# A change to a kernel

A Trainium2 kernel in raw Bass. Each change is traced through the code before it is run; then its result is given, and at the end why.

## The inputs

The reference program's inputs, by name, type and shape:

~~~text
x: float32 [16, 64, 256]
ctx_2048: float32 [16, 64, 256]
mask_BxS2_bk0: bool [16, 64]
L0_attn_Wq: float32 [256, 256]
L0_attn_Wk: float32 [256, 256]
L0_attn_Wv: float32 [256, 256]
L0_attn_Wo: float32 [256, 256]
L0_ffn_w_router: float32 [8, 256]
L0_ffn_wg: float32 [8, 640, 256]
L0_ffn_wu: float32 [8, 640, 256]
L0_ffn_wd: float32 [8, 256, 640]
L0_ffn_sg: float32 [2, 640, 256]
L0_ffn_su: float32 [2, 640, 256]
L0_ffn_sd: float32 [2, 256, 640]
L1_attn_Wq: float32 [256, 256]
L1_attn_Wk: float32 [256, 64]
L1_attn_Wv: float32 [256, 64]
L1_attn_Wo: float32 [256, 256]
L1_attn_lam: float32 [16]
L1_ffn_router_w: float32 [16, 256]
L1_ffn_expert_bias: float32 [16]
L1_ffn_gate_proj: float32 [16, 256, 224]
L1_ffn_up_proj: float32 [16, 256, 224]
L1_ffn_down_proj: float32 [16, 224, 256]
~~~

## The kernel

This version passes the check below. Parts that the changes do not touch are left out, as marked.

~~~python
from contextlib import ExitStack
import numpy as np
import concourse.bass as bass
from concourse import mybir
F32 = mybir.dt.float32
F32R = mybir.dt.float32r
BF16 = mybir.dt.bfloat16
U8 = mybir.dt.uint8
ALU = mybir.AluOpType
ACT = mybir.ActivationFunctionType
AX = mybir.AxisListType.X
P = 128
BATCH, SEQ, D = 16, 64, 256
TOKENS = BATCH * SEQ
TILES = TOKENS // P
# ... lines 16 to 20 left out
KV = 4
JP = 2
# ... lines 23 to 28 left out
E1, I1, TOP1 = 16, 224, 4
# ... lines 30 to 36 left out
MORE1 = (TOKENS * TOP1 - E1) // P
BLOCKS1 = FIXED1 + MORE1
REGION1 = TOKENS // P
SPARE1 = E1 * REGION1
# ... lines 41 to 46 stand in the diff
K_ALL = 621
R_BLK, R_UP, R_ALL = 0, 48, 176
A_QK, A_V, A_O, A_R = 0, 512, 768, 1024
A_ALL = 1032
W_QK, W_V, W_O, W_R = 0, 320, 384, 640
W_ALL = 656
def end_program(nc, semaphores):
    nc.clear_and_free_semaphores(semaphores)
# ... lines 55 to 57 left out
        self.eng, self.sem, self.per_round = eng, sem, per_round
    def start(self, i, n=0):
        self.base, self.n = i * self.per_round, n
    def done(self, ins):
        ins.then_inc(self.sem, 1)
        self.n += 1
    def wait(self):
        self.eng.wait_ge(self.sem, self.base + self.n)
    def end(self):
        assert self.n == self.per_round, (self.n, self.per_round)
def bc(ap, axis, n):
    ap = ap.unsqueeze(axis)
    shape = list(ap.shape)
    shape[axis] = n
    return ap.broadcast_to(shape)
def decoder_kernel(nc, x, consts, routing, w_attn0, ctx_rows, ctx_cols, ctx_lhs, blank_values, mask, w_shared0, w_routed0, w_attn1, lam, bias1, w_ffn1,
                   out, ctx_dram, blank_ctx, rows0_dram, y0_dram, rows1_dram, y1_dram):
    with ExitStack() as whole:
        X = whole.enter_context(nc.sbuf_tensor("X", [P, TILES, D], F32))
        K = whole.enter_context(nc.sbuf_tensor("K", [P, K_ALL], F32))
        KR = whole.enter_context(nc.sbuf_tensor("KR", [P, R_ALL], F32))
        ps = whole.enter_context(nc.psum_tensor("ps", [P, 8, 512], F32))
        dest0 = whole.enter_context(nc.sbuf_tensor("dest0", [P, TOP0, TILES], mybir.dt.int32))
        wk0 = whole.enter_context(nc.sbuf_tensor("wk0", [P, TOP0, TILES], F32))
        with nc.sbuf_tensor("XN", [P, TILES, D], F32) as XN, \
                nc.sbuf_tensor("xh", [P, C, TOKENS], F32R) as xh, \
                nc.sbuf_tensor("xl", [P, C, TOKENS], F32R) as xl, \
                nc.sbuf_tensor("logits0", [P, TILES, E0], F32) as logits0, ExitStack() as early:
            raw0 = [early.enter_context(nc.sbuf_tensor(f"raw0{n}", [P, WC0], F32)) for n in range(W_SLOTS0)]
            w0_loaded = [nc.alloc_semaphore(f"w0_loaded{n}") for n in range(W_SLOTS0)]
            attention0(nc, x, consts, routing, w_attn0, ctx_rows, ctx_cols, mask, X, XN, xh, xl, K, KR, ps, logits0, rows0_dram,
                       rows1_dram, w_shared0, raw0, w0_loaded)
            routed_experts(nc, "f0", w_shared0, w_routed0, rows0_dram, y0_dram, X, XN, xh, xl, K, KR, ps, logits0, dest0, wk0,
                           raw0, w0_loaded, ctx_rows, ctx_dram, blank_ctx)
        eb1 = whole.enter_context(nc.sbuf_tensor("eb1", [P, MORE1], mybir.dt.int32))
        rb1 = whole.enter_context(nc.sbuf_tensor("rb1", [P, MORE1], mybir.dt.int32))
# ... lines 94 to 102 stand in the diff
    semaphores = []
    with ctx:
        def sb(name, shape, dt=F32):
            return ctx.enter_context(nc.sbuf_tensor("a_" + name, shape, dt))
        def slots(name, shape, dt=F32):
            return [sb(f"{name}{s}", shape, dt) for s in range(2)]
        def sem(name):
            semaphores.append(nc.alloc_semaphore("a_" + name))
            return semaphores[-1]
        W = sb("W", [P, C, A_ALL])
        idb = sb("idb", [P, P], BF16)
        causal = sb("causal", [P, SEQ], BF16)
# ... lines 115 to 120 left out
        blank = sb("blank", [P, REGION1, ROW1])
# ... lines 122 to 142 left out
        xs = slots("xs", [P, P])
# ... lines 144 to 147 left out
        x_loaded = [sem(f"x_loaded{h}") for h in range(2)]
        w_loaded = sem("w_loaded")
# ... lines 150 to 197 left out
        block = ctx.enter_context(nc.Block())
        ident = K[:, K_ID:K_ID + P]
# ... lines 200 to 202 left out
        def bank(s, n):
# ... lines 204 to 207 left out
        def _(sp):
            sp.dma_start(K[:], consts).then_inc(k_loaded, 16)
            sp.dma_start(X[:, 0:2], x[:, 0:2]).then_inc(x_loaded[0], 16)
            sp.dma_start(W[:], w_attn).then_inc(w_loaded, 16)
            sp.dma_start(X[:, 2:TILES], x[:, 2:TILES]).then_inc(x_loaded[1], 16)
            sp.dma_start(KR[:], routing).then_inc(mask_loaded, 16)
# ... lines 214 to 221 left out
            sp.dma_start(rows_dram.rearrange("(b p) d -> p b d", p=P), bc(empty[:], 1, BLOCKS0)).then_inc(rows_cleared, 16)
# ... lines 223 to 226 left out
            sp.dma_start(rows1_dram[SPARE1], blank[:, 0]).then_inc(regions_cleared, 16)
# ... lines 228 to 239 left out
        def _(pool):
# ... lines 241 to 243 left out
            nc.gpsimd.memset(blank[:, :, D + E1:ROW1], 2 * FAR).then_inc(blank_set, 1)
# ... lines 245 to 280 left out
        def _(dve):
            step = Steps(dve, dve_step, 0)
            step.start(0)
            def set_masks():
                nc.vector.tensor_copy(idb[:], ident)
                nc.vector.tensor_copy(causal[:], K[:, K_CAUSAL:K_CAUSAL + SEQ]).then_inc(causal_set, 1)
# ... lines 287 to 301 left out
            def take(t):
                if t is None:
                    return
                if t == 0:
                    dve.wait_ge(k_loaded, 16)
                    dve.wait_ge(x_loaded[0], 16)
                if t == 2:
                    dve.wait_ge(x_loaded[1], 16)
# ... lines 310 to 322 left out
            def place_k(t, c):
# ... lines 324 to 328 left out
                nc.vector.tensor_tensor(
                    Kbd[s][:, c].rearrange("p b (h k) -> p b h k", h=CH), bc(kT[:, c], 2, CH),
                    bc(bc(K[:, K_H16:K_H16 + CH], 1, B2), 3, SEQ), ALU.mult).then_inc(k_placed, 1)
# ... lines 332 to 348 left out
            def add_attention(t):
# ... lines 350 to 352 left out
                nc.vector.tensor_tensor(X[:, t, :], bank(t % 2, 0)[:, 0:D], X[:, t, :], ALU.add).then_inc(x_added, 1)
                dve.wait_ge(x_added, t + 1)
                normalise(t, 1)
            def x_shift(t):
# ... lines 357 to 365 left out
                nc.vector.tensor_reduce(xm[s][:, 0:1], xs[s][:], AX, ALU.max, negate=True).then_inc(x_max_ready, 1)
# ... lines 367 to 406 left out
        def _(act):
            def apply_norm(t, k):
# ... lines 409 to 413 left out
                nc.scalar.activation(to, X[:, t, :], ACT.Identity, bias=shift_by[k][s][:], scale=rstd[k][s][:]).then_inc(xn_ready[k], 1)
# ... lines 415 to 434 left out
            def keep_qT(t):
# ... lines 436 to 439 left out
                nc.scalar.copy(qT[s][:], bank(s, 0)[:, 0:D].rearrange("p (c t) -> p c t", c=C)).then_inc(qT_ready, 1)
# ... lines 441 to 446 left out
            def keep_pT(t, h):
# ... lines 448 to 451 left out
                nc.scalar.copy(PT[s][:, 4 * h:4 * h + 4, :], bank(s, h).rearrange("p (h q) -> p h q", h=4)).then_inc(pT_ready[h], 1)
            def keep_aT(t):
# ... lines 454 to 457 left out
                nc.scalar.copy(aT[s][:], bank(s, 2)[:, 0:D].rearrange("p (c t) -> p c t", c=C)).then_inc(aT_ready, 1)
            def x_exps(t):
# ... lines 460 to 463 left out
                nc.scalar.activation(xs[s][:], xs[s][:], ACT.Exp, bias=xm[s][:, 0:1], accum_out=xm[s][:, 1:2]).then_inc(x_exp_ready, 1)
# ... lines 465 to 501 left out
        def _(pe):
# ... lines 503 to 516 left out
            def project(t):
# ... lines 518 to 520 left out
                if t == 0:
                    pe.wait_ge(w_loaded, 16)
# ... lines 523 to 640 left out
    end_program(nc, semaphores)
def routed_experts(nc, tag, w_shared, w_routed, rows_dram, y_dram, X, XN, xh, xl, K, KR, ps, logits, dest, wk, raw, w_loaded,
                   ctx_rows, ctx_dram, blank_ctx):
    ctx = ExitStack()
    semaphores = list(w_loaded)
# ... lines 646 to 652 left out
    R_SLOTS, X_SLOTS = 3, 6
# ... lines 654 to 660 left out
    with ctx:
        def sb(name, shape, dt=F32):
            return ctx.enter_context(nc.sbuf_tensor(f"{tag}_{name}", shape, dt))
        def sem(name):
            semaphores.append(nc.alloc_semaphore(f"{tag}_{name}"))
            return semaphores[-1]
# ... lines 667 to 681 left out
        after = sb("after", [P, BLOCKS0, E0])
# ... lines 683 to 688 left out
        eb = sb("eb", [P, BLOCKS0], mybir.dt.int32)
# ... lines 690 to 699 left out
        xs = [sb(f"xs{n}", [P, D]) for n in range(X_SLOTS)]
# ... lines 701 to 729 left out
        scattered = sem("scattered")
        rg_loaded = [sem(f"rg_loaded{n}") for n in range(R_SLOTS)]
        rd_loaded = [sem(f"rd_loaded{n}") for n in range(R_SLOTS)]
        xs_loaded = [sem(f"xs_loaded{n}") for n in range(X_SLOTS)]
# ... lines 734 to 753 left out
        def _(sp):
            for j in range(W_SLOTS, SHARED_CHUNKS):
                sp.wait_ge(wh_ready, j - W_SLOTS + 1)
                sp.wait_ge(wl_ready, j - W_SLOTS + 1)
                sp.dma_start(raw[j % W_SLOTS][:], w_shared[j]).then_inc(w_loaded[j % W_SLOTS], 16)
# ... lines 759 to 769 left out
            def load_rows(b):
                if b >= X_SLOTS:
                    sp.wait_ge(x_turned, b - X_SLOTS + 1)
                sp.dma_start(xs[b % X_SLOTS][:], rows_dram[b * P:(b + 1) * P]).then_inc(xs_loaded[b % X_SLOTS], 16)
            def store_block(b):
                sp.wait_ge(y_kept, b + 1)
                sp.dma_start(y_dram[b * P:(b + 1) * P], ys[b % 2][:]).then_inc(y_stored[b % 2], 16)
# ... lines 777 to 780 left out
            sp.wait_ge(scattered, 16 * TILES * TOP0)
            for b in range(X_SLOTS):
                load_rows(b)
            for b in range(BLOCKS0):
# ... lines 785 to 790 left out
                if b == CTX_AT:
                    sp.wait_ge(row_set, 1)
                    for n in range(SB):
                        sp.dma_start(blank_ctx[:, n], row_of[:].bitcast(F32)).then_inc(blank_stored, 16)
                if b == CTX_AT + CTX_PARTS:
                    sp.wait_ge(ctx_high, CTX_PARTS)
                    sp.dma_start(ctx_dram[0].rearrange("t p d -> p t d"), chigh[:].bitcast(F32)).then_inc(ctx_stored, 16)
                    sp.wait_ge(ctx_low, CTX_PARTS)
                    sp.dma_start(ctx_dram[1].rearrange("t p d -> p t d"), craw[:]).then_inc(ctx_stored, 16)
# ... lines 800 to 804 left out
        def _(pool):
            nc.gpsimd.memset(ones[:], 1.0).then_inc(ones_set, 1)
            pool.wait_ge(slots_ready, 1)
            for t in range(TILES):
                for k in range(TOP0):
                    pool.indirect_dma_start(rows_dram, bass.IndirectOffsetOnAxis(ap=dest[:, k, t:t + 1], axis=0), XN[:, t, :], None
                                            ).then_inc(scattered, 16)
        @block.scalar
        def _(act):
            def split(j):
                act.wait_ge(w_loaded[j % W_SLOTS], 16 * (j // W_SLOTS + 1))
# ... lines 816 to 844 left out
            for u in range(RU):
                if u % PER == 0 and CTX_AT <= u // PER < CTX_AT + CTX_PARTS:
                    high_ctx(u // PER - CTX_AT)
                if u == PER:
                    act.wait_ge(row_cleared, 1)
                    nc.scalar.copy(row_of[96:100], bc(K[96:100, K_ONE4:K_ONE4 + G4], 2, D)).then_inc(row_set, 1)
# ... lines 851 to 856 left out
        def _(dve):
# ... lines 858 to 867 left out
            tri = K[:, K_TRI0:K_TRI0 + E0 * E0].rearrange("p (e f) -> p e f", f=E0)
# ... lines 869 to 874 left out
            def compare():
                other, own = bc(scores[:], 2, E0), bc(scores[:], 3, E0)
# ... lines 877 to 1006 left out
            for t in range(TILES):
                dve.wait_ge(turned, t + 1)
                nc.vector.tensor_tensor(X[:, t, :], ps[:, t % 4, 0:D], X[:, t, :], ALU.add).then_inc(x_added, 1)
        @block.tensor
        def _(pe):
# ... lines 1012 to 1070 left out
            def turn_x(b):
                pe.wait_ge(xs_loaded[b % X_SLOTS], 16 * (b // X_SLOTS + 1))
                if b >= 1:
                    pe.wait_ge(x_kept, b)
                for c in range(C):
                    mm = nc.tensor.transpose(ps[:, 6, c * P:(c + 1) * P], xs[b % X_SLOTS][:, c * P:(c + 1) * P], ident)
# ... lines 1077 to 1121 left out
                for c in range(C):
                    part = oT[c][t // 4][:, (t % 4) * P:(t % 4 + 1) * P]
                    mm = nc.tensor.transpose(ps[:, t % 4, c * P:(c + 1) * P], part, ident)
                mm.then_inc(turned, 1)
# ... lines 1126 to 1132 stand in the diff
    BLK = 2 * KV
    SC = (HD // 2) ** -0.5
    XSC = 8.0 ** -0.5
    QROWS, KROWS = 96, 96 + G4
# ... lines 1137 to 1140 left out
    FIRST, RETS, OUT = 3, 5, 7
# ... lines 1142 to 1146 left out
    assert sorted(M_TURN + G_TURN) == list(range(TURNS))
    with ctx:
        def sb(name, shape, dt=F32):
            return ctx.enter_context(nc.sbuf_tensor("b_" + name, shape, dt))
        def slots(name, shape, dt=F32):
            return [sb(f"{name}{s}", shape, dt) for s in range(2)]
        def sem(name):
            semaphores.append(nc.alloc_semaphore("b_" + name))
            return semaphores[-1]
        W = sb("W", [P, C, W_ALL])
        idb = sb("idb", [P, P], BF16)
        sel = sb("sel", [P, SB, 2, 3, 32], F32R)
        causal = sb("causal", [P, SEQ], BF16)
# ... lines 1160 to 1167 left out
        above = sb("above", [P, E1, E1])
        equal = sb("equal", [P, E1, E1])
# ... lines 1170 to 1173 left out
        hit = slots("hit", [P, TOP1, E1])
        slot_at = slots("slot_at", [P, E1])
        destf = slots("destf", [P, TOP1])
        dest = slots("dest", [P, TOP1], mybir.dt.int32)
        row = slots("row", [P, ROW1])
# ... lines 1179 to 1186 left out
        big = sb("big", [P, E1, REGION1 - 1])
        square = sb("square", [P, E1, E1])
        after = sb("after", [P, MORE1, E1])
# ... lines 1190 to 1207 left out
        Kbd = slots("Kbd", [P, BLK, SEQ])
        Vbd = slots("Vbd", [P, B2, 2, 2 * HD])
        mx = slots("mx", [P, UNITS * BLK])
# ... lines 1211 to 1246 left out
        read_cross = sem("read_cross")
# ... lines 1248 to 1285 left out
        compared = sem("compared")
        ranked = sem("ranked")
# ... lines 1288 to 1294 left out
        dest_ready = sem("dest_ready")
        scattered = [sem(f"scattered{s}") for s in range(2)]
        block_step = sem("block_step")
        block = ctx.enter_context(nc.Block())
        ident = K[:, K_ID:K_ID + P]
# ... lines 1300 to 1305 left out
        def _(sp):
            sp.dma_start(W[:], w_attn).then_inc(loaded, 16)
            sp.dma_start(biast[:], bc(bias, 0, P)).then_inc(loaded, 16)
            for jj in range(2):
                sp.dma_start(lamt[jj * SEQ:(jj + 1) * SEQ], bc(lam[jj], 0, SEQ)).then_inc(loaded, 16)
            def load_v(t, s):
                sp.dma_start(vraw[s][:], ctx_lhs[t]).then_inc(ctx_loaded[s], 16)
            def place_ctx(t, s):
                for n, part in enumerate((0, 1, 0)):
                    for g in range(G4):
                        rows = slice(32 * n + 8 * g, 32 * n + 8 * g + 8)
                        src = ctx_dram[part, t].rearrange("(b g r) n -> g r b n", b=SB, g=G4)[g]
                        sp.dma_start(Cx[s][rows, :, g, :].bitcast(F32), src).then_inc(ctx_placed[s], 16)
            sp.wait_ge(gathered[0], 16 * TOP0)
            for s in range(2):
                sp.dma_start(Cx[s][:].bitcast(F32), blank_ctx).then_inc(cx_blank[s], 16)
                sp.dma_start(VT[s][:], blank_values).then_inc(vt_blank[s], 16)
# ... lines 1323 to 1329 left out
                    load_v(i * 2 + s, s)
                    sp.wait_ge(ret_ready, i * 2 + s - 1)
                    place_ctx(i * 2 + s, s)
            for n in range(W_SLOTS1):
# ... lines 1334 to 1339 stand in the diff
            step.start(0)
            nc.gpsimd.memset(half[:], -0.5)
            nc.gpsimd.memset(ones[:], 1.0).then_inc(ones_set, 1)
            def gather(t):
                for k in range(TOP0):
                    pool.indirect_dma_start(yg[t][k][:], None, y_dram, bass.IndirectOffsetOnAxis(ap=y_dest[:, k, t:t + 1], axis=0)
# ... lines 1346 to 1380 left out
            def normalise_diff(t, b):
                if t is None:
                    return
                s, u = t % 2, slice(b * JP, (b + 1) * JP)
                pool.wait_ge(relu_ready, t * B2 + b + 1)
                pool.wait_ge(dsum_ready, t * B2 + b + 1)
# ... lines 1387 to 1393 stand in the diff
                step.done(nc.gpsimd.tensor_tensor(equal[:], equal[:], tri, ALU.mult))
                step.wait()
                nc.gpsimd.tensor_tensor(above[:], above[:], equal[:], ALU.add).then_inc(ranked, 1)
            def scatter(t):
# ... lines 1398 to 1400 left out
                pool.wait_ge(dest_ready, t + 1)
                for k in range(TOP1):
                    pool.indirect_dma_start(rows_dram.rearrange("b p d -> (b p) d"),
                                            bass.IndirectOffsetOnAxis(ap=dest[t % 2][:, k:k + 1], axis=0), row[t % 2][:], None
                                            ).then_inc(scattered[t % 2], 16)
# ... lines 1406 to 1433 left out
        def _(dve):
# ... lines 1435 to 1437 left out
            def set_masks():
                nc.vector.tensor_copy(idb[:], ident)
                nc.vector.tensor_copy(causal[:], K[:, K_CAUSAL:K_CAUSAL + SEQ]).then_inc(mask_set, 1)
            def set_selectors():
# ... lines 1442 to 1446 left out
                nc.vector.tensor_copy(upper[:], KR[:, R_UP:R_UP + P])
# ... lines 1448 to 1451 left out
            def add_rows(t):
                dve.wait_ge(gathered[t], 16 * TOP0)
                for k in range(TOP0):
                    ins = nc.vector.scalar_tensor_tensor(out=X[:, t, :], in0=yg[t][k][:], scalar=wk[:, k, t:t + 1], in1=X[:, t, :],
# ... lines 1456 to 1466 left out
            def take(t):
                if t is not None:
                    dve.wait_ge(rows_added, t + 1)
                    normalise(X[:, t, :], t % 2, 0)
            def rope(t):
# ... lines 1472 to 1476 left out
                nc.vector.tensor_tensor(qk[s][:].rearrange("p (h d) -> p h d", d=HD), src.rearrange("p (h d) -> p h d", d=HD),
                                        bc(K[:, K_COS1:K_COS1 + HD], 1, HEADS + KV), ALU.mult)
                q4 = src.rearrange("p (h e d) -> p h e d", e=2, d=HD // 2)
                sin = bc(K[:, K_SIN1:K_SIN1 + HD], 1, HEADS + KV).rearrange("p h (e d) -> p h e d", e=2)
                r4 = rot[s][:].rearrange("p (h e d) -> p h e d", e=2, d=HD // 2)
                nc.vector.tensor_tensor(r4, q4[:, :, ::-1, :], sin, ALU.mult).then_inc(rope_parts, 1)
            def place_k(t):
# ... lines 1484 to 1486 left out
                nc.vector.tensor_tensor(Kbd[t % 2][:], bc(ps[:, 1, 0:SEQ], 1, BLK), bc(K[:, K_B8:K_B8 + BLK], 2, SEQ),
                                        ALU.mult).then_inc(k_placed, 1)
            def shift(t, k):
# ... lines 1490 to 1494 left out
                m = mx[s][:, u * BLK:(u + 1) * BLK]
# ... lines 1496 to 1525 left out
            def add_attention(t):
# ... lines 1527 to 1529 left out
                nc.vector.tensor_tensor(X[:, t, :], ps[:, 1, 0:D], X[:, t, :], ALU.add).then_inc(x_added, 1)
                dve.wait_ge(x_added, t + 1)
                normalise(X[:, t, :], t % 2, 1)
            def query_rows(t):
# ... lines 1534 to 1537 left out
                nc.vector.tensor_scalar(xq[:], X[:, t, :], mv[s][:, 0:1], rstd[s][:], ALU.subtract, ALU.mult).then_inc(xn_ready[1], 1)
# ... lines 1539 to 1544 left out
            def maxima(t, k):
# ... lines 1546 to 1548 left out
                nc.vector.tensor_reduce(smax[t % 2][:, k // C, k % C, :], ps[:, FIRST:FIRST + 2, :].rearrange("p u (g n) -> p (u g) n", g=2),
                                        AX, ALU.max, negate=True).then_inc(s_max, 1)
            def add_cross(t):
# ... lines 1552 to 1556 left out
                nc.vector.tensor_tensor(crossed[:], ps[:, OUT, 0:D], rden[:], ALU.mult).then_inc(read_cross, 1)
                dve.wait_ge(read_cross, t + 1)
                step.done(nc.vector.tensor_tensor(X[:, t, :], crossed[:], X[:, t, :], ALU.add))
                step.wait()
                normalise(X[:, t, :], 2, 2)
            def place(t):
# ... lines 1563 to 1565 left out
                step.done(nc.vector.tensor_tensor(hit[s][:], hit[s][:], bc(slot_at[s][:], 1, TOP1), ALU.mult))
# ... lines 1567 to 1569 left out
                nc.vector.tensor_copy(dest[s][:], destf[s][:]).then_inc(dest_ready, 1)
            def take_slots(t):
                dve.wait_ge(prefixed, t + 1)
                nc.vector.tensor_tensor(slot_at[t % 2][:], ps[:, t % 2, 0:E1], K[:, K_REG:K_REG + E1], ALU.add).then_inc(slots_read, 1)
                place(t)
            def take_logits(t):
# ... lines 1576 to 1580 left out
                if 0 < t < TILES - 1:
                    dve.wait_ge(prefixed, t)
                    nc.vector.tensor_tensor(slot_at[1 - s][:], ps[:, OUT, D:D + E1], K[:, K_REG:K_REG + E1], ALU.add).then_inc(slots_read, 1)
# ... lines 1584 to 1587 left out
            def expert_probs(t):
# ... lines 1589 to 1596 left out
                other, mine = bc(probs[s][:], 1, E1), bc(probs[s][:], 2, E1)
                nc.vector.tensor_tensor(above[:], other, mine, ALU.is_gt)
                nc.vector.tensor_tensor(equal[:], other, mine, ALU.is_equal).then_inc(compared, 1)
            def pick(t):
# ... lines 1601 to 1607 stand in the diff
                step.wait()
                nc.vector.tensor_copy(chosen[:, t * E1:(t + 1) * E1], picked[s][:]).then_inc(chosen_ready, 1)
                step.done(nc.vector.tensor_tensor(kept[s][:], probs[s][:], picked[s][:], ALU.mult))
                step.wait()
                step.done(nc.vector.tensor_reduce(total[s][:], kept[s][:], AX, ALU.add))
                nc.vector.tensor_tensor(hit[s][:], bc(rank[s][:], 1, TOP1), bc(KR[:, R_BLK:R_BLK + TOP1], 2, E1),
# ... lines 1614 to 1616 left out
                nc.vector.tensor_scalar(row[s][:, D + E1:ROW1], rank[s][:], float(TOKENS), K[:, K_TOK + t:K_TOK + t + 1],
# ... lines 1618 to 1620 left out
            def assign_blocks():
                b_steps.start(0)
                dve.wait_ge(counted, 1)
                iota = KR[:, R_BLK:R_BLK + E1]
                nc.vector.tensor_tensor(own[:, 0:FIXED1], bc(iota, 2, FIXED1), bc(iota, 1, FIXED1), ALU.is_equal)
                b_steps.done(nc.vector.tensor_scalar(share[:], ps[:, 2, 0:E1], 1.0 / P, None, ALU.mult))
                b_steps.wait()
                b_steps.done(nc.vector.tensor_tensor(big[:], bc(share[:], 2, REGION1 - 1), bc(KR[:, R_BLK + 1:R_BLK + REGION1], 1, E1), ALU.is_gt))
# ... lines 1629 to 1631 left out
                tri = K[:, K_TRI1:K_TRI1 + E1 * E1].rearrange("p (e f) -> p e f", f=E1)
                nc.vector.tensor_scalar(skip[:], extra[:], -1.0, float(REGION1), ALU.mult, ALU.add)
                b_steps.done(nc.vector.tensor_tensor(square[:], bc(extra[:], 1, E1), tri, ALU.mult))
# ... lines 1635 to 1639 left out
                b_steps.done(nc.vector.tensor_tensor(after[:], bc(upto[:], 1, MORE1), bc(KR[:, R_BLK:R_BLK + MORE1], 2, E1), ALU.is_le))
# ... lines 1641 to 1647 left out
                nc.vector.tensor_copy(eb[:], ebf[:])
                b_steps.done(nc.vector.tensor_tensor(rbf[:], rbf[:], KR[:, R_BLK + 1:R_BLK + 1 + MORE1], ALU.add))
                b_steps.wait()
                nc.vector.tensor_scalar(rb[:], rbf[:], float(SPARE1), None, ALU.min)
                nc.vector.tensor_tensor(own[:, FIXED1:BLOCKS1], bc(ebf[:], 2, E1), bc(iota, 1, MORE1), ALU.is_equal)
# ... lines 1653 to 1704 left out
        def _(act):
            def apply_norm(t, k):
# ... lines 1707 to 1710 left out
                if k == 2 and t >= 2:
                    act.wait_ge(scattered[t % 2], 16 * TOP1 * (t // 2))
                to = row[t % 2][:, 0:D] if k == 2 else xn[t % 2][:]
                nc.scalar.activation(to, X[:, t, :], ACT.Identity, bias=shift_by[n][:], scale=rstd[n][:]).then_inc(xn_ready[k], 1)
            def keep_xT(t, k):
# ... lines 1716 to 1718 left out
                to, bank = (xT[t % 2], int(t == 1)) if k == 0 else (cT, OUT)
                nc.scalar.copy(to[:], ps[:, bank, 0:D].rearrange("p (c t) -> p c t", c=C)).then_inc(xT_ready[k], 1)
# ... lines 1721 to 1736 left out
            def exps(t, b):
# ... lines 1738 to 1740 left out
                eb = e[t % 2][:, b * JP:(b + 1) * JP].rearrange("p u g h k -> p (u g h k)")
                nc.scalar.activation(eb, eb, ACT.Exp, scale=SC).then_inc(exp_ready, 1)
# ... lines 1743 to 1777 left out
            def keep_q(t):
# ... lines 1779 to 1781 left out
                nc.scalar.copy(Q[t % 2][0:QROWS].rearrange("p b m -> p (b m)"),
                               ps[0:QROWS, FIRST:FIRST + 2, :].rearrange("p u n -> p (u n)")).then_inc(q_ready, 1)
            def keep_max(t, b):
# ... lines 1785 to 1787 left out
                nc.scalar.copy(Q[t % 2][QROWS:KROWS, b], ps[QROWS:KROWS, RETS + M_TURN[b] % 2, 0:D]).then_inc(turn_read, 1)
# ... lines 1789 to 1801 left out
            def exp_logits(t):
# ... lines 1803 to 1806 left out
                nc.scalar.activation(lexp[s][:], lg[s][:], ACT.Exp, bias=lmax[s][:], accum_out=lsum[s][:]).then_inc(l_exp, 1)
# ... lines 1808 to 1854 left out
        def _(pe):
            def turn_xn(t, k):
# ... lines 1857 to 1863 left out
                else:
                    pe.wait_ge(read_cross, t + 1)
                of, bank = (xn[t % 2], int(t == 1)) if k == 0 else (row[t % 2], OUT)
# ... lines 1867 to 1910 left out
            def score(t, j):
# ... lines 1912 to 1924 left out
                for b in range(B2):
                    bank = ps[:, (j * B2 + b) % 3, :]
                    nc.tensor.matmul(bank.rearrange("p (h k) -> p h k", k=SEQ), idb[:], bc(causal[:], 1, BLK),
                                     start=True, stop=False)
                for b in range(B2):
                    rows = slice(b * SEQ, (b + 1) * SEQ)
                    bank = ps[:, (j * B2 + b) % 3, :]
# ... lines 1932 to 1966 left out
            def spread_q(t):
# ... lines 1968 to 1975 left out
                for b in range(SB):
                    at = slice(b % 2 * D, (b % 2 + 1) * D)
                    for n in range(2):
                        mm = nc.tensor.matmul(ps[0:QROWS, FIRST + b // 2, at], sel[:, b, n].rearrange("p n r -> p (n r)"),
                                              (xq_hi, xq_lo)[n][:], start=(n == 0), stop=(n == 1))
                mm.then_inc(q_spread, 1)
            def first_scores(t, n):
# ... lines 1983 to 1990 left out
                nc.tensor.matmul(ps[:, FIRST + n % 2, :], Q[s][0:QROWS, b, c * P:(c + 1) * P],
                                 Cx[s][0:QROWS, b, 2 * h:2 * h + 2, :].rearrange("p g n -> p (g n)"),
                                 start=True, stop=True).then_inc(s_ready, 1)
            def turn_max(t, b):
# ... lines 1995 to 1999 left out
                for c in range(C):
                    mm = nc.tensor.matmul(ps[QROWS:KROWS, RETS + M_TURN[b] % 2, c * P:(c + 1) * P], smax[t % 2][:, b, c, :], ident,
                                          start=True, stop=True, tile_position=(0, QROWS))
                mm.then_inc(turn_filled, 1)
            def second_scores(t, g):
# ... lines 2005 to 2010 left out
                for c in range(C):
                    mm = nc.tensor.matmul(ps[:, RETS + G_TURN[g] % 2, c * D:(c + 1) * D], Cx[s][0:KROWS, g // G4, g % G4, c * P:(c + 1) * P],
# ... lines 2013 to 2052 left out
            def route(t):
                if t is None:
                    return
                pe.wait_ge(xT_ready[2], t + 1)
                if 0 < t < TILES - 1:
                    count_in_front(t - 1, ps[:, OUT, D:D + E1])
                for c in range(C):
# ... lines 2060 to 2068 stand in the diff
            pe.wait_ge(loaded, 64)
            pe.wait_ge(rows_added, 1)
            keep_busy(8)
            for n in SPAN:
                e_, a_, b_, c_ = tiles(n)
                if a_ == 0:
                    keep_busy(3)
# ... lines 2076 to 2082 left out
                if a_ in (0, 1):
                    keep_busy(5)
                score(a_, 1)
                if a_ == 0:
# ... lines 2087 to 2090 left out
                    keep_busy(6)
                    pe.wait_ge(diff_ready, 1)
                    keep_busy(8)
                    pe.wait_ge(relu_ready, 1)
                    keep_busy(4)
                second_scores(c_, 9)
                second_scores(c_, 10)
                spread_q(b_)
                if b_ == 0:
                    keep_busy(6)
                weigh_ctx(c_, 1)
# ... lines 2102 to 2112 stand in the diff
                first_scores(b_, 3)
                if b_ == 0:
                    keep_busy(8)
                second_scores(c_, 14)
# ... lines 2117 to 2119 left out
                first_scores(b_, 5)
                turn_max(b_, 0)
                weigh_ctx(c_, 3)
                turn_probs(a_, 0)
# ... lines 2124 to 2130 stand in the diff
                turn_max(b_, 1)
                weigh_values(a_)
                second_scores(b_, 3)
                turn_xn(front(e_), 0)
                project_out(a_)
                first_scores(b_, 8)
                first_scores(b_, 9)
                second_scores(b_, 4)
                project(front(e_))
# ... lines 2140 to 2146 stand in the diff
                turn_qk(front(e_))
                second_scores(b_, 6)
                first_scores(b_, 12)
                first_scores(b_, 13)
            count_in_front(TILES - 1, ps[:, 1, 0:E1])
# ... lines 2152 to 2161 stand in the diff
    with ctx:
        def sb(name, shape, dt=F32):
            return ctx.enter_context(nc.sbuf_tensor(f"{tag}_{name}", shape, dt))
        def sem(name):
            semaphores.append(nc.alloc_semaphore(f"{tag}_{name}"))
# ... lines 2167 to 2173 stand in the diff
        hT = [sb(f"hT{n}", [P, 2, P]) for n in range(2)]
        aux = [sb(f"aux{n}", [P, 2, E1]) for n in range(2)]
        pick = [sb(f"pick{n}", [P, 2]) for n in range(A_SLOTS)]
        to = [sb(f"to{n}", [P, 1], mybir.dt.int32) for n in range(A_SLOTS)]
# ... lines 2178 to 2184 stand in the diff
        x_kept = sem("x_kept")
        scored = sem("scored")
        silu = sem("silu")
        h_ready = sem("h_ready")
# ... lines 2189 to 2202 left out
        block = ctx.enter_context(nc.Block())
        ident = K[:, K_ID:K_ID + P]
# ... lines 2205 to 2207 left out
        def _(sp):
            def load_weights(b):
                if b < FIXED1:
                    expert = b
                else:
                    expert = sp.value_load(eb[0:1, b - FIXED1:b - FIXED1 + 1], min_val=0, max_val=E1 - 1)
                if b >= W_SLOTS:
                    sp.wait_ge(down_done, b - W_SLOTS + 1)
                sp.dma_start(rw[b % W_SLOTS][:], w_dram[expert]).then_inc(w_loaded[b % W_SLOTS], 16)
            def load_rows(b):
                if b < FIXED1:
                    at = b * REGION1
                else:
                    at = sp.value_load(rb[0:1, b - FIXED1:b - FIXED1 + 1], min_val=0, max_val=SPARE1)
                if b >= X_SLOTS:
# ... lines 2223 to 2230 stand in the diff
            for b in range(W_SLOTS, X_SLOTS):
                load_rows(b)
            for b in range(W_SLOTS, BLOCKS1):
                if b + X_SLOTS - W_SLOTS < BLOCKS1:
                    load_rows(b + X_SLOTS - W_SLOTS)
# ... lines 2236 to 2238 left out
            per_tile = y_dram[0:TOP1 * TOKENS].rearrange("(k t p) d -> t p k d", k=TOP1, p=P)
            for t in range(TILES):
                sp.dma_start(yk[t][:], per_tile[t]).then_inc(yk_loaded[t], 16)
            for t in range(TILES):
                sp.wait_ge(x_added, t + 1)
                sp.dma_start(out[:, t, :], X[:, t, :]).then_inc(stored, 16)
            sp.wait_ge(stored, 16 * TILES)
        @block.gpsimd
        def _(pool):
# ... lines 2248 to 2250 left out
            for b in range(BLOCKS1):
                pool.wait_ge(to_ready, b + 1)
                pool.wait_ge(y_kept, b + 1)
                pool.indirect_dma_start(y_dram, bass.IndirectOffsetOnAxis(ap=to[b % A_SLOTS][:, 0:1], axis=0), ys[b % Y_SLOTS][:], None
# ... lines 2255 to 2271 left out
        def _(dve):
# ... lines 2273 to 2277 left out
            def pick_own(b):
                dve.wait_ge(xs_loaded[b % X_SLOTS], 16 * (b // X_SLOTS + 1))
                nc.vector.tensor_tensor(aux[b % 2][:], xs[b % X_SLOTS][:, D:ROW1].rearrange("p (a e) -> p a e", a=2), bc(own[:, b, :], 1, 2),
# ... lines 2281 to 2293 left out
            nc.vector.tensor_scalar(nowhere[:], KR[:, R_BLK:R_BLK + BLOCKS1], float(P), K[:, K_PAD:K_PAD + 1], ALU.mult,
# ... lines 2295 to 2311 left out
            for t in range(TILES):
# ... lines 2313 to 2315 left out
                nc.vector.tensor_tensor(X[:, t, :], X[:, t, :], yk[t][:, 2], ALU.add).then_inc(whole_sum, 1)
                dve.wait_ge(whole_sum, t + 1)
                dve.wait_ge(pair_sum, t + 1)
                nc.vector.tensor_tensor(X[:, t, :], ps[:, t, 0:D], X[:, t, :], ALU.add).then_inc(x_added, 1)
        @block.tensor
        def _(pe):
            def turn_x(b):
                pe.wait_ge(xs_loaded[b % X_SLOTS], 16 * (b // X_SLOTS + 1))
                if b >= 1:
                    pe.wait_ge(x_kept, b)
                for c in range(C):
                    mm = nc.tensor.transpose(ps[:, 6, c * P:(c + 1) * P], xs[b % X_SLOTS][:, c * P:(c + 1) * P], ident)
                mm.then_inc(x_turned, 1)
            def gate_up(b):
                pe.wait_ge(w_loaded[b % W_SLOTS], 16 * (b // W_SLOTS + 1))
# ... lines 2331 to 2333 left out
                for c in range(C):
                    mm = nc.tensor.matmul(ps[:, b % 4, 0:GU], xT[b % 2][:, c, :], rw[b % W_SLOTS][:, c * GU:(c + 1) * GU],
# ... lines 2336 to 2344 left out
            def down(b):
# ... lines 2346 to 2348 left out
                for c, n in enumerate((P, I1 - P)):
                    mm = nc.tensor.matmul(down_bank(b), hT[b % 2][0:n, c, :], rw[b % W_SLOTS][0:n, DN + c * D:DN + (c + 1) * D],
                                          start=(c == 0), stop=(c == 1))
                mm.then_inc(down_done, 1)
# ... lines 2353 to 2358 stand in the diff
                if b + 1 < BLOCKS1:
                    turn_x(b + 1)
                if b >= 1:
                    turn_h(b - 1)
# ... lines 2363 to 2367 left out
            keep_busy(24)
# ... lines 2369 to 2371 left out
            keep_busy(30)
# ... lines 2373 to 2377 left out
    end_program(nc, semaphores)
def tables():
# ... lines 2380 to 2392 left out
    for at, n in ((K_TRI0, E0), (K_TRI1, E1)):
# ... lines 2394 to 2397 left out
    k[:, K_PAD] = TOP1 * TOKENS + p
# ... lines 2399 to 2404 left out
def blank_values():
# ... lines 2406 to 2411 left out
def kernel(x, ctx_2048, mask_BxS2_bk0, L0_attn_Wq, L0_attn_Wk, L0_attn_Wv, L0_attn_Wo, L0_ffn_w_router, L0_ffn_wg,
# ... lines 2413 to 2443 left out
    arrays = {
# ... lines 2445 to 2450 left out
        "ctx_lhs": ctx.reshape(TILES, GT, 8, C, P).transpose(0, 4, 3, 1, 2),
        "blank_values": blank_values(),
# ... lines 2453 to 2456 left out
        "lam": a["L1_attn_lam"].reshape(KV, JP, 2).transpose(2, 1, 0),
        "bias1": a["L1_ffn_expert_bias"],
        "w_ffn1": experts(a["L1_ffn_gate_proj"], a["L1_ffn_up_proj"], a["L1_ffn_down_proj"]),
# ... lines 2460 to 2468 left out
    rows1 = nc.dram_tensor("rows1", (SPARE1 + 1, P, ROW1), F32).ap()
# ... lines 2470 to 2473 left out
~~~

## The check

Each version is built for the chip and then run in the instruction-level simulator with its race detector on. The run must end, and the outputs must be finite and agree with the reference within bounds. A version can fail by a data race, a semaphore race, a deadlock, NaN or inf, wrong values, a read of memory that it has not written, or a refusal by the build. The simulator fills memory that was never written with NaN and refuses most reads of bytes that still belong to an earlier tile. The race detector takes semaphore waits and drains, with what follows from them, as order. Queue order serves between TensorE's matmuls and transposes, except in the row-tile case below; on another engine it does not order a compute instruction's write after an earlier compute instruction's read, whatever the distance. It also counts as data races, when nothing orders them, two engines on one PSUM bank and 32-partition quadrant, reads included; two matmuls from different row tiles of one tiling mode into one bank and quadrant; and two Pool instructions in which different Q7 cores both read or both write the same 16 partitions, the cores being counted from each operand's start partition. A wait on an engine's compute instruction covers its earlier compute instructions. Most reads of SBUF or PSUM bytes last written under another tensor's name are refused, padding included.

## Change 1, to the kernel above

~~~diff
--- before.py
+++ after.py
@@ -41,6 +41,7 @@
 ROW1 = D + 2 * E1
 W1 = C * 2 * I1 + 2 * D
 W_SLOTS1 = 4
+X_FIRST1 = 4
 FAR = 16384.0
 K_ID, K_COS, K_SIN0, K_SIN1, K_H16, K_B8, K_CAUSAL, K_TRI0, K_TRI1, K_ONE4, K_COS1, K_TOK, K_REG, K_PAD = (
     0, 128, 144, 160, 176, 184, 192, 256, 320, 576, 580, 596, 604, 620)
@@ -94,9 +95,11 @@
         own1 = whole.enter_context(nc.sbuf_tensor("own1", [P, BLOCKS1, E1], F32))
         rw1 = [whole.enter_context(nc.sbuf_tensor(f"rw1{n}", [P, W1], F32)) for n in range(W_SLOTS1)]
         w1_loaded = [nc.alloc_semaphore(f"w1_loaded{n}") for n in range(W_SLOTS1)]
+        xs1 = [whole.enter_context(nc.sbuf_tensor(f"xs1{n}", [P, ROW1], F32)) for n in range(X_FIRST1)]
+        x1_loaded = [nc.alloc_semaphore(f"x1_loaded{n}") for n in range(X_FIRST1)]
         attention1(nc, w_attn1, ctx_lhs, blank_ctx, blank_values, lam, bias1, X, K, KR, ps, ctx_dram, y0_dram, dest0, wk0, rows1_dram, w_ffn1, rw1, w1_loaded, eb1, rb1,
-                   own1)
-        sparse_experts(nc, "f1", w_ffn1, rows1_dram, y1_dram, X, K, KR, ps, rw1, w1_loaded, eb1, rb1, own1, out)
+                   own1, xs1, x1_loaded)
+        sparse_experts(nc, "f1", w_ffn1, rows1_dram, y1_dram, X, K, KR, ps, rw1, w1_loaded, eb1, rb1, own1, xs1, x1_loaded, out)
 def attention0(nc, x, consts, routing, w_attn, ctx_rows, ctx_cols, mask, X, XN, xh, xl, K, KR, ps, logits, rows_dram,
                rows1_dram, w_shared, raw, w_shared_loaded):
     ctx = ExitStack()
@@ -1126,7 +1129,8 @@
             for _ in range(10):
                 nc.tensor.matmul(ps[:, 5, :], zeros[:, 0:P], zeros[:], start=True, stop=True)
     end_program(nc, semaphores)
-def attention1(nc, w_attn, ctx_lhs, blank_ctx, blank_values, lam, bias, X, K, KR, ps, ctx_dram, y_dram, y_dest, wk, rows_dram, w_ffn, rw, w_loaded, eb, rb, own):
+def attention1(nc, w_attn, ctx_lhs, blank_ctx, blank_values, lam, bias, X, K, KR, ps, ctx_dram, y_dram, y_dest, wk, rows_dram, w_ffn, rw, w_loaded, eb, rb, own, xs,
+               x_loaded):
     ctx = ExitStack()
     semaphores = []
     UNITS = B2 * JP
@@ -1334,6 +1338,8 @@
                 sp.dma_start(rw[n][:], w_ffn[n]).then_inc(w_loaded[n], 16)
             for s in range(2):
                 sp.wait_ge(scattered[s], 16 * TOP1 * TILES // 2)
+            for b in range(X_FIRST1):
+                sp.dma_start(xs[b][:], rows_dram[b * REGION1]).then_inc(x_loaded[b], 16)
         @block.gpsimd
         def _(pool):
             step = Steps(pool, pool_step, 0)
@@ -1387,7 +1393,7 @@
                 db = d[s][:, u].rearrange("p u g k -> p (u g) k")
                 nc.gpsimd.tensor_tensor(db, db, bc(dsum[s][:, b * JP * KV:(b + 1) * JP * KV], 2, SEQ), ALU.mult).then_inc(probs_ready, 1)
             def rank_experts(t):
-                if t is None:
+                if t is None or t == TILES - 1:
                     return
                 pool.wait_ge(compared, t + 1)
                 tri = K[:, K_TRI1:K_TRI1 + E1 * E1].rearrange("p (e f) -> p e f", f=E1)
@@ -1601,7 +1607,15 @@
                 if t is None:
                     return
                 s = t % 2
-                dve.wait_ge(ranked, t + 1)
+                if t < TILES - 1:
+                    dve.wait_ge(ranked, t + 1)
+                else:
+                    dve.wait_ge(compared, t + 1)
+                    tri = K[:, K_TRI1:K_TRI1 + E1 * E1].rearrange("p (e f) -> p e f", f=E1)
+                    step.done(nc.vector.tensor_tensor(equal[:], equal[:], tri, ALU.mult))
+                    step.wait()
+                    step.done(nc.vector.tensor_tensor(above[:], above[:], equal[:], ALU.add))
+                    step.wait()
                 step.done(nc.vector.tensor_reduce(rank[s][:], above[:], AX, ALU.add))
                 step.wait()
                 step.done(nc.vector.tensor_scalar(picked[s][:], rank[s][:], float(TOP1) - 0.5, None, ALU.is_lt))
@@ -2060,9 +2074,9 @@
                     mm = nc.tensor.matmul(ps[:, OUT, 0:E1], cT[:, c, :], W[:, c, W_R:W_R + E1],
                                           start=(c == 0), stop=(c == C - 1))
                 mm.then_inc(logits_ready, 1)
-            def keep_busy(n):
+            def keep_busy(n, bank=RETS):
                 for _ in range(n):
-                    nc.tensor.matmul(ps[:, RETS, :].rearrange("p (h k) -> p h k", k=SEQ), idb[:], bc(causal[:], 1, BLK),
+                    nc.tensor.matmul(ps[:, bank, :].rearrange("p (h k) -> p h k", k=SEQ), idb[:], bc(causal[:], 1, BLK),
                                      start=True, stop=True)
             pe.wait_ge(mask_set, 1)
             keep_busy(22)
@@ -2102,11 +2116,15 @@
                 if c_ == TILES - 1:
                     count_in_front(TILES - 2, ps[:, 0, 0:E1])
                 turn_max(c_, 3)
+                if c_ == TILES - 1:
+                    keep_busy(4, FIRST)
                 first_scores(b_, 0)
                 first_scores(b_, 1)
                 if b_ == 0:
                     keep_busy(4)
                 second_scores(c_, 11)
+                if c_ == TILES - 1:
+                    keep_busy(3, FIRST)
                 second_scores(c_, 12)
                 second_scores(c_, 13)
                 first_scores(b_, 2)
@@ -2124,7 +2142,13 @@
                 second_scores(b_, 0)
                 first_scores(b_, 6)
                 first_scores(b_, 7)
+                if c_ == TILES - 1:
+                    keep_busy(3, FIRST)
                 spread_ret(c_)
+                if c_ == TILES - 1:
+                    keep_busy(8, FIRST)
+                    pe.wait_ge(read_cross, TILES)
+                    keep_busy(10, FIRST)
                 second_scores(b_, 1)
                 second_scores(b_, 2)
                 turn_probs(a_, 1)
@@ -2140,7 +2164,13 @@
                 turn_xn(c_, 2)
                 first_scores(b_, 10)
                 first_scores(b_, 11)
+                if c_ == TILES - 1:
+                    keep_busy(2, FIRST)
                 route(c_)
+                if c_ == TILES - 1:
+                    keep_busy(8, FIRST)
+                    pe.wait_ge(compared, TILES)
+                    keep_busy(8, FIRST)
                 second_scores(b_, 5)
                 if e_ == 0:
                     keep_busy(3)
@@ -2152,10 +2182,14 @@
             for t in range(TILES):
                 mm = nc.tensor.matmul(ps[:, 2, 0:E1], ones[:], chosen[:, t * E1:(t + 1) * E1], start=(t == 0), stop=(t == TILES - 1))
             mm.then_inc(counted, 1)
+            pe.wait_ge(dest_ready, TILES)
+            keep_busy(22, FIRST)
+            pe.wait_ge(scattered[(TILES - 1) % 2], 16 * (TOP1 * TILES // 2 - 1))
+            keep_busy(10, FIRST)
     end_program(nc, semaphores)
-def sparse_experts(nc, tag, w_dram, rows_dram, y_dram, X, K, KR, ps, rw, w_loaded, eb, rb, own, out):
+def sparse_experts(nc, tag, w_dram, rows_dram, y_dram, X, K, KR, ps, rw, w_loaded, eb, rb, own, xs_first, x_loaded, out):
     ctx = ExitStack()
-    semaphores = list(w_loaded)
+    semaphores = list(w_loaded) + list(x_loaded)
     W_SLOTS, X_SLOTS, Y_SLOTS, A_SLOTS = 2 * W_SLOTS1, 10, 4, 4
     GU, HID = 2 * I1, 2 * P
     DN = C * GU
@@ -2167,7 +2201,7 @@
             return semaphores[-1]
         rw = rw + [sb(f"rw{n}", [P, W1]) for n in range(W_SLOTS1, W_SLOTS)]
         w_loaded = w_loaded + [sem(f"w_loaded{n}") for n in range(W_SLOTS1, W_SLOTS)]
-        xs = [sb(f"xs{n}", [P, ROW1]) for n in range(X_SLOTS)]
+        xs = xs_first + [sb(f"xs{n}", [P, ROW1]) for n in range(X_FIRST1, X_SLOTS)]
         xT = [sb(f"xT{n}", [P, C, P]) for n in range(2)]
         gate = [sb(f"gate{n}", [P, I1]) for n in range(2)]
         h = [sb(f"h{n}", [P, HID]) for n in range(2)]
@@ -2178,7 +2212,7 @@
         ys = [sb(f"ys{n}", [P, D]) for n in range(Y_SLOTS)]
         nowhere = sb("nowhere", [P, BLOCKS1])
         yk = [sb(f"yk{t}", [P, TOP1, D]) for t in range(TILES)]
-        xs_loaded = [sem(f"xs_loaded{n}") for n in range(X_SLOTS)]
+        xs_loaded = x_loaded + [sem(f"xs_loaded{n}") for n in range(X_FIRST1, X_SLOTS)]
         h_set = sem("h_set")
         nowhere_set = sem("nowhere_set")
         x_turned = sem("x_turned")
@@ -2223,8 +2257,6 @@
                     sp.wait_ge(x_turned, b - X_SLOTS + 1)
                     sp.wait_ge(aux_masked, b - X_SLOTS + 1)
                 sp.dma_start(xs[b % X_SLOTS][:], rows_dram[at]).then_inc(xs_loaded[b % X_SLOTS], 16)
-            for b in range(W_SLOTS1):
-                load_rows(b)
             for b in range(W_SLOTS1, W_SLOTS):
                 load_weights(b)
                 load_rows(b)
@@ -2353,6 +2385,7 @@
             def keep_busy(n):
                 for _ in range(n):
                     nc.tensor.transpose(ps[:, 6, 0:P], ident, ident)
+            keep_busy(8)
             turn_x(0)
             for b in range(BLOCKS1):
                 gate_up(b)
~~~

### Trace

1. The hunks, in order.
   - `X_FIRST1 = 4` is a new constant.
   - `xs1` gets four `[P, ROW1]` F32 tensors in `whole`, with four semaphores `x1_loaded`. Both go to `attention1` and `sparse_experts`.
   - `attention1` gains the parameters `xs`, `x_loaded`.
   - SP gets four loads of `rows_dram[b * REGION1]` after its waits on `scattered`.
   - Pool's `rank_experts` skips t = 7, and DVE's `pick` does that ranking on `equal`, `above`.
   - `keep_busy` takes a bank, and calls on bank FIRST = 3 are added where `c_ == TILES - 1`, with PE waits on `read_cross` and `compared`.
   - The PE tail waits on `dest_ready` and `scattered[1]`, each followed by fillers.
   - `sparse_experts` extends its semaphore list, reuses the four slots, drops the first `load_rows` loop, and adds `keep_busy(8)` on bank 6.

2. Sizes. ROW1 = 256 + 32 = 288 floats, so 1152 bytes per slot and 4608 bytes for four. They now live through `attention1` too, while in `sparse_experts` they replace four of its ten. The total in `attention1` cannot be formed from the printed lines.

3. Do the early loads read finished rows? TILES = 8, TOP1 = 4. SP waits `scattered[0]` and `scattered[1]` at 16 * 4 * 8 // 2 = 256 each. Each parity gets 4 tiles x 4 DMAs x 16 = 256, so every scatter has landed. Then b = 0..3 reads regions 0, 8, 16, 24, the same addresses as `load_rows` for b < FIXED1. The rows come from these scatters and the layer 0 clearing. The slots are written under the name that is read later, and each slot has its own semaphore. This closes.

4. Are the counts right in `sparse_experts`? Blocks 0..3 wait `xs_loaded[b] >= 16`, which is now `x1_loaded[b]`. Blocks 4..7 load with the weights, then 8 and 9 in `range(W_SLOTS, X_SLOTS)`. Block 10 reuses slot 0, behind `x_turned >= 1` and `aux_masked >= 1`, and its reader waits 32. Each load occurs once, and the semaphores are released in the final list as `w_loaded` is. No count is off.

5. Is the ranking on DVE ordered? For t = 6, Pool ends with `.then_inc(ranked, 1)` and `pick(6)` waits `ranked >= 7`, so Pool is finished with `above` and `equal`. `expert_probs(7)` writes both and the second write raises `compared` to 8. `pick(7)` waits 8, which covers the earlier write as well. `equal *= tri` is followed by `step.done` and `step.wait`, and `above += equal` likewise, before the reduce. The DVE operands are F32 in SBUF and start at partition 0. Pool no longer touches them at t = 7. No printed line wants `ranked` at 8. Closed.

6. Could bank 3 still be read when the fillers start? Its printed readers are `keep_q` on ACT and `maxima` on DVE. `spread_q` and, in its printed calls, `first_scores` fill it for `b_`, the stage in front of `c_`. `tiles` is left out, but a tile is at `b_` before `c_`, so with tile 7 at `c_` no later tile is left for `b_`. The first filler comes after `turn_max(c_, 3)`, which transposes `smax[1][:, 3, c]` for c = 0, 1, the results of the last `maxima`, k = 6 and 7. Its wait is in left-out lines, but the operand is DVE output and that matmul needs it. After those maxima nothing printed reads bank 3. The other work sits in 0..2, 5, 6 and 7, so the fillers meet no other engine. Matmuls on PE among themselves are in queue order with the full array.

7. Can the new PE waits close a cycle? `read_cross >= 8` is raised by `add_cross(7)`, which reads bank OUT, and `spread_ret(c_)` is issued before the wait. `turn_xn(7, 2)` already needs the same count later. `compared >= 8` comes from `expert_probs(7)` after `route(7)`; the prefix sum for tile 6 was issued earlier through `count_in_front(TILES - 2, ...)`. `dest_ready >= 8` follows `count_in_front(7)`, already issued, as is the `counted` matmul. The scatter then needs Pool only. No cycle appears.

8. The filler at the start of `sparse_experts` transposes `ident` into bank 6 ahead of `turn_x(0)`. The first consumer of bank 6 is behind `x_turned`, raised afterwards. That ordering holds.

9. The remaining wait is `pe.wait_ge(scattered[(TILES - 1) % 2], 16 * (TOP1 * TILES // 2 - 1))`. The index is 1 and the value is 16 * 15 = 240. Which increments raise the count to 240? Tiles 1, 3 and 5 give 3 x 64 = 192. Then `scatter(7)` issues four indirect DMAs in a loop after a single `pool.wait_ge(dest_ready, 8)`, each with `.then_inc(scattered[1], 16)`, and no printed wait stands between them. They run together from 192 to 256. A count of 240 needs 48 of their 64, and any three of the four supply it, or parts of all four.

10. Does the queue make it definite? The Trainium skill's DMA page says that two DMAs in flight sharing one semaphore can fill one another's count, and that completion through the same engines is not ordered. So the increments that release PE are not fixed. The other printed waits on this family avoid this: `act.wait_ge(scattered[t % 2], 16 * TOP1 * (t // 2))` asks 64, 128, 192 before the next tile of that parity has its row, and SP asks for the full 256. Nothing behind the PE wait uses the rows, only fillers on bank 3, so neither data nor values suffer. But the check counts a wait that different increments can meet as a failure by itself, and this fits it on every schedule.

11. Weighing. The moved loads, the DVE ranking, the bank 3 fillers and the new dependencies hold as far as the printed lines show. The partial wait at 240 is the one fault, met at the tail of `attention1`. The residual doubt is whether the detector takes the four same-queue DMAs' increments as ordered. The forecast is a semaphore race.

Verdict before the run: it fails with a semaphore race (chance of passing: 25 in 100).

### Result

The version failed with a semaphore race.

~~~text
SemaphoreRace: PE (I-9377) waits for semaphore $198 b_scattered1 >= 240, which can be met by Pool (I-5468) (incremented it to 208), Pool (I-5471) (incremented it to 224), Pool (I-5474) (incremented it to 240) and also by Pool (I-5471) (incremented it to 224), Pool (I-5474) (incremented it to 240), Pool (I-5477) (incremented it to 256): on hardware the wait may pass after either.
~~~

## Trying a fix

Step 9 found this wait. I-5468, I-5471, I-5474 and I-5477 are likely the four DMAs of `scatter(7)`, taking `b_scattered1` from 192 to 256; the message shows 240 met with or without I-5468. The repair must count all four, as SP's wait does.

~~~diff
--- before.py
+++ after.py
@@ -2185,5 +2185,5 @@
             pe.wait_ge(dest_ready, TILES)
             keep_busy(22, FIRST)
-            pe.wait_ge(scattered[(TILES - 1) % 2], 16 * (TOP1 * TILES // 2 - 1))
+            pe.wait_ge(scattered[(TILES - 1) % 2], 16 * TOP1 * TILES // 2)
             keep_busy(10, FIRST)
     end_program(nc, semaphores)
~~~

At 256 every increment of the odd tiles is needed, so no other set can meet the wait. SP already waits for the same total, and the scatter of tile 7 does not depend on PE after `dest_ready`, so no cycle appears. Both groups of tail fillers and the early loads stay. The remaining risk is a data race, on bank 3 or in a left-out line, that the first message hid; the printed readers of that bank make it unlikely. Chance of passing: 88 in 100.

The patched version passed the check.

The run confirms that no other set of increments meets the wait at 256; the patched version was not run on a chip. The patch cures the fault. It gives up the overlap of the last `keep_busy(10, FIRST)` with the remainder of tile 7's scatter. The forecast that this scatter needs nothing from PE after `dest_ready` rests partly on left-out lines; the run met no deadlock. No single hunk was tested alone. Counting all four increments was not the only repair: dropping the wait, behind which the printed lines show only fillers, would remove this race too.

## Why change 1 failed

The rule: for a wait for at least a count, an increment that the wait did not count is safe when it is ordered after the wait or after the increments that the wait counted. It races when it is ordered after neither and the wait can also be met with it in place of a counted one. The message applies this in its words "on hardware the wait may pass after either".

Before the change the printed waits kept to it. ACT's waits come before the next tile of that parity has its row, so that tile's increments follow the wait, and SP's wait counts them all.

On a chip the wait really can pass at different points. Yet in the printed lines only `keep_busy(10, FIRST)` follows it; those matmuls read `idb` and `causal` and write bank 3, no scattered row. SP's loads wait for the full 256 themselves. So only the checker objects here.

The trace in hindsight. Step 9 decided it, and it holds. Step 10 rightly separated the ambiguous wait from any damage to data. The doubt in step 11, whether same-queue DMAs count as ordered, is settled: the checker does not order their increments. Step 6 leaned on the left-out `tiles` and on the left-out wait of `turn_max`, and step 2 left the space total open. The patched version keeps those fillers and the four `xs1` slots, so both closed in its run.

To carry over. When a wait is added on a semaphore that several DMAs in flight share, check that every increment which its value does not count is ordered after the wait or after the increments that it counts; where the DMAs are not ordered among themselves, a value one DMA short of the full count can be met by different sets, even from one queue.
